# A change to a kernel

A Trainium2 kernel in raw Bass. Each change is traced through the code before it is run; then its result is given, and at the end why.

## The inputs

From the reference program:

~~~python
kernel_name = 'mk_prb_d1_jaxref_r8_70d9e1'
~~~

The reference program's inputs, by name, type and shape:

~~~text
L0_attn_hidden_states: float32 [1, 2048, 256]
L0_attn_Wq: float32 [256, 256]
L0_attn_bq: float32 [256]
L0_attn_Wk: float32 [256, 256]
L0_attn_bk: float32 [256]
L0_attn_Wv: float32 [256, 256]
L0_attn_bv: float32 [256]
L0_attn_Wo: float32 [256, 256]
L0_attn_bo: float32 [256]
L0_ffn_router_w: float32 [8, 256]
L0_ffn_gate_w: float32 [8, 176, 256]
L0_ffn_up_w: float32 [8, 176, 256]
L0_ffn_down_w: float32 [8, 256, 176]
~~~

## The kernel

This version passes the check below. Parts that the changes do not touch are left out, as marked.

~~~python
from contextlib import ExitStack
import concourse.bass as bass
from concourse import mybir
ALU = mybir.AluOpType
ACT = mybir.ActivationFunctionType
AX = mybir.AxisListType
F32 = mybir.dt.float32
BF16 = mybir.dt.bfloat16
F16 = mybir.dt.float16
I32 = mybir.dt.int32
U32 = mybir.dt.uint32
P = 128
S, HID, HEADS = 2048, 256, 16
DH = HID // HEADS
NT = S // P
HC = HID // P
START = -(-S // 10)
RECENT = S // 4
NK = START + RECENT
E, I = 8, 176
IH = I // 2
EPS = 1e-5
SCALE = DH ** -0.5
NSLOT = NT + E - 1
QB = 512
NQB = S // QB
CHUNKS = [(0, P, 0), (P, START - P, 1)] + [
# ... lines 28 to 32 left out
RING = 3
# ... lines 34 to 45 left out
C_ID, C_TRI, C_ONE, C_CNT = 0, P, 2 * P, 3 * P
C_REV = C_CNT + NT
C_SLOT = C_REV + E
C_END = C_SLOT + NSLOT
def layer(nc, x_d, wqk_d, wv_d, wo_d, bqk_d, bvo_d, rt_d, gu_d, dn_d, tab_d, const_d,
          q_dram, k_dram, o_dram, sum_dram, recip_dram, sorted_dram, y_dram, out_d):
    with ExitStack() as ctx:
        def sb(name, shape, dt=F32):
            return ctx.enter_context(nc.sbuf_tensor(name, shape, dt))
        def sem(name):
            return ctx.enter_context(nc.semaphore(name))
# ... lines 57 to 61 left out
        tab = sb("tab", [P, 2, S])
# ... lines 63 to 66 left out
        bqk = sb("bqk", [P, 2 * HC])
        bvo = sb("bvo", [P, 2 * HID])
        const = sb("const", [P, C_END])
        gu = sb("gu", [P, E * HC * 2 * I])
        dn = sb("dn", [IH, E * 2 * HID])
        probs = sb("probs", [P, RING, S])
        rot = probs[:, :, :].rearrange("p r (a n) -> p r a n", a=4)
# ... lines 74 to 78 left out
        o_st = [sb(f"o_st{n}", [P, QB]) for n in range(RING)]
        sum_c = sb("sum_c", [P, RING, NT])
        recip_c = sb("recip_c", [P, RING, NT])
        parts = sb("parts", [P, 2, 3, 2, QB], BF16)
# ... lines 83 to 88 left out
        shift = sb("shift", [P, NT])
        mx = sb("mx", [P, RING, NT])
# ... lines 91 to 110 stand in the diff
        temps = probs[:, :, :].rearrange("p r n -> p (r n)")
        xsT, th, ga, hid, hidT = [], [], [], [], []
        at = 0
        for n in range(2):
            for group, rows, size in ((xsT, P, HC * P), (th, P, I), (ga, P, I), (hid, P, I)):
                group.append(temps[0:rows, at:at + size])
                at += size
            hidT.append(temps[0:IH, at:at + 2 * P] if n == 0 else hidT_1[:])
            at += 2 * P if n == 0 else 0
        logits_T = o_st[0]
        xs = [o_st[n // 2][:, HID * (n % 2):HID * (n % 2) + HID] for n in range(XR)]
        last_recip = o_st[1]
        xn_dram = sorted_dram[0:S, :]
        at_lane = wqk[:, 2:4, :].rearrange("p w n -> p (w n)").bitcast(F16).rearrange("p (t n) -> p t n", t=NT)
# ... lines 125 to 130 stand in the diff
        def bank(n):
            return ps[:, 512 * n:512 * n + 512]
        turned_neg = ps[0:2 * NT, 2048 - P // 2:2048].bitcast(BF16)
        early_turned_neg = ps[0:2 * NT, 4096 - P // 2:4096].bitcast(BF16)
        slot_sums = bank(1)[:, 0:NSLOT]
        ident, tri, ones = (const[:, c:c + P] for c in (C_ID, C_TRI, C_ONE))
        x_in = [sem(f"x_in{g}") for g in range(4)]
        x_first = sem("x_first")
        const_in, wqk_in, tab_in = sem("const_in"), sem("wqk_in"), sem("tab_in")
        wv_in, rt_in, expert_w_in, wo_in = (sem(n) for n in ("wv_in", "rt_in", "expert_w_in", "wo_in"))
        dve_step = sem("dve_step")
        var_ready, std_ready, xn_ready = sem("var_ready"), sem("std_ready"), sem("xn_ready")
        scale_ready, xn_on_act = sem("scale_ready"), sem("xn_on_act")
        last_xnT_ready = sem("last_xnT_ready")
# ... lines 145 to 153 stand in the diff
        parts_stored = [sem(f"parts_stored{n}") for n in range(2)]
        v_in_psum, v_read = sem("v_in_psum"), sem("v_read")
        ones_ready, id16_ready, iota_ready = sem("ones_ready"), sem("id16_ready"), sem("iota_ready")
        lane_ready, slot_ready, slots_summed, token_ready = (
            sem(n) for n in ("lane_ready", "slot_ready", "slots_summed", "token_ready"))
        xn_stored, residual_ready, expert_ready = sem("xn_stored"), sem("residual_ready"), sem("expert_ready")
        xs_in = [sem(f"xs_in{n}") for n in range(XR)]
        ys_stored = [sem(f"ys_stored{n}") for n in range(XR)]
        xs_turned, xsT_ready, gu_done, tanh_done, half_done, hid_done = (
            sem(n) for n in ("xs_turned", "xsT_ready", "gu_done", "tanh_done", "half_done", "hid_done"))
        hid_turned, hidT_ready, down_done, ys_ready = (
            sem(n) for n in ("hid_turned", "hidT_ready", "down_done", "ys_ready"))
        gathered = sem("gathered")
        qk_loaded, v_loaded = sem("qk_loaded"), sem("v_loaded")
        q_late = [sem(f"q_late{b}") for b in range(1, NQB)]
        max_scored, max_reduced = sem("max_scored"), sem("max_reduced")
        neg_hi, neg_ready, neg_turned, neg_copied, neg_loaded = (
            sem(n) for n in ("neg_hi", "neg_ready", "neg_turned", "neg_copied", "neg_loaded"))
        scored, exp_done, pv_done, o_copied, o_stored = (
            sem(n) for n in ("scored", "exp_done", "pv_done", "o_copied", "o_stored"))
        attn_in = [sem(f"attn_in{n}") for n in range(3)]
        last_in = [sem(f"last_in{b}") for b in range(NQB)]
        last_inverted = sem("last_inverted")
        sum_stored, sum_in, recip_done, recip_stored = (
            sem(n) for n in ("sum_stored", "sum_in", "recip_done", "recip_stored"))
        attn_ready, out_proj, y_added, out_ready, out_stored = (
            sem(n) for n in ("attn_ready", "out_proj", "y_added", "out_ready", "out_stored"))
        PROJ = [(0, 0, START, 0), (0, S - RECENT, RECENT, START)] + [
# ... lines 182 to 189 stand in the diff
        V_ORDER = (4, 5, 0, 1, 2, 3)
# ... lines 191 to 206 stand in the diff
            xv = x_d.rearrange("(t p) d -> p t d", p=P)
            sp.dma_start(x_sb[:, 0:2, :], xv[:, 0:2, :]).then_inc(x_first, 16)
            for g in range(4):
                t0 = 4 * g if g else 2
                sp.dma_start(x_sb[:, t0:4 * g + 4, :], xv[:, t0:4 * g + 4, :]).then_inc(x_in[g], 16)
                if g == 1:
                    sp.dma_start(const[:], const_d).then_inc(const_in, 16)
                    sp.dma_start(rt[:], rt_d).then_inc(rt_in, 16)
            sp.dma_start(wqk[:, 0:2, :].rearrange("p w n -> p (w n)"), wqk_d).then_inc(wqk_in, 16)
            sp.dma_start(bqk[:], bqk_d).then_inc(wqk_in, 16)
            sp.dma_start(tab[:].rearrange("p a n -> p (a n)"), tab_d).then_inc(tab_in, 16)
            sp.dma_start(wv[:], wv_d).then_inc(wv_in, 16)
# ... lines 219 to 228 stand in the diff
            for g in range(4):
                sp.wait_ge(xn_ready, g + 1)
# ... lines 231 to 239 stand in the diff
                sp.dma_start(q_op[slot][DH * term:DH * term + DH, c0:c1],
                             q_dram[part, bass.ds(h * DH, DH), c0:c1]).then_inc(done, 16)
            def load_k(h, slot, term):
                part = (0, 1, 2, 0, 1, 0)[term]
                sp.dma_start(k_op[slot][DH * term:DH * term + DH, :],
                             k_dram[part, bass.ds(h * DH, DH), :]).then_inc(qk_loaded, 16)
# ... lines 246 to 252 left out
            def load_q_block(b, done):
                for term in range(6):
                    load_q(0, 0, term, QB * b, QB * b + QB, done)
# ... lines 256 to 264 stand in the diff
                    store_part(u, part)
                if s == 4:
# ... lines 267 to 290 left out
            def store_o(h, slot):
                sp.wait_ge(o_copied, h + 1)
                sp.dma_start(sum_dram[bass.ds(h, 1), :].rearrange("a (b n) -> (a b) n", b=NQB),
                             o_st[slot][DH:P:VW, :]).then_inc(sum_stored, 16)
                for b in range(NQB):
                    sp.dma_start(o_dram[bass.ds(h * DH, DH), QB * b:QB * b + QB],
                                 o_st[slot][VW * b:VW * b + DH, :]).then_inc(o_stored, 16)
# ... lines 298 to 315 left out
            def load_attn(h0, h1, done):
# ... lines 317 to 320 left out
                for h in range(h0, h1):
                    sp.dma_start(recips[h * DH % P:h * DH % P + DH, m, :],
                                 recip_dram[h:h + 1, :].broadcast_to([DH, S])).then_inc(done, 16)
# ... lines 324 to 337 left out
            for b in range(NQB):
                sp.dma_start(attnT[P - DH:P, HC - 1, QB * b:QB * b + QB],
                             o_st[0][VW * b:VW * b + DH, :]).then_inc(last_in[b], 16)
# ... lines 341 to 351 left out
        def _(pool):
            for n in range(RING):
                pool.memset(k_op[n][KR:KM, :], 1.0).then_inc(ones_ready, 1)
                pool.wait_ge(ones_ready, n + 1)
            pool.iota(lane, [[1, P]], base=0, channel_multiplier=0).then_inc(iota_ready, 1)
# ... lines 357 to 362 stand in the diff
                if t >= XR:
                    pool.wait_ge(xs_turned, t - XR + 1)
                pool.indirect_dma_start(
                    out=xs[t % XR], out_offset=None, in_=xn_dram,
                    in_offset=bass.IndirectOffsetOnAxis(ap=token_of[:, t:t + 1], axis=0)
                ).then_inc(xs_in[t % XR], 16)
# ... lines 369 to 381 stand in the diff
                        copy_v(h, h)
            pool.wait_ge(route_ready, 1)
            for n in range(XR):
                pool.wait_ge(ys_stored[n], 16 * len(range(n, NSLOT, XR)))
            for t in range(NT):
                pool.indirect_dma_start(
                    out=y_tok[:, t, :], out_offset=None, in_=y_dram,
                    in_offset=bass.IndirectOffsetOnAxis(ap=row_of[:, t:t + 1], axis=0)
                ).then_inc(gathered, 16)
            pool.wait_ge(wv_in, 32)
            for t in range(NT):
                ins = pool.tensor_tensor(x_sb[:, t, :], x_sb[:, t, :], bvo[:, HID:2 * HID], ALU.add)
# ... lines 394 to 401 left out
        def _(pe):
# ... lines 403 to 434 left out
            for j in range(QB // P):
                ins = pe.transpose(bank(7)[:, P * j:P * j + P], logits_T[:, P * j:P * j + P], ident)
            ins.then_inc(logits_ready, 1)
            def project_v(c):
                rows, tile = CHUNKS[c][1:]
                for m in range(HC):
# ... lines 441 to 462 stand in the diff
            pe.wait_ge(rank_read, 1)
# ... lines 464 to 475 stand in the diff
                if t > 0:
                    pe.wait_ge(xsT_ready, t)
# ... lines 478 to 485 stand in the diff
                for m in range(HC):
                    ins = pe.matmul(bank(b)[:, 0:2 * I], xsT[b][:, P * m:P * m + P],
                                    gu[:, bass.ds(e * (HC * 2 * I) + 2 * I * m, 2 * I)],
# ... lines 489 to 495 stand in the diff
                for m in range(2):
                    ins = pe.matmul(bank(4 + b)[:, 0:HID], hidT[b][:, P * m:P * m + P],
                                    dn[:, bass.ds(e * (2 * HID) + HID * m, HID)],
# ... lines 499 to 520 left out
            def max_tile(h, t, slot):
                pe.wait_ge(max_reduced, h * NT + t - 1)
                at = 1024 * (t % 2)
# ... lines 524 to 527 left out
                for c0, n in ((0, 512), (512, NK - 512)):
                    ins = pe.matmul(ps[:, at + c0:at + c0 + n], q_op[slot][0:KR, P * t:P * t + P],
                                    k_op[slot][0:KR, c0:c0 + n], start=True, stop=True)
                ins.then_inc(max_scored, 1)
            def turn_neg(h, slot, into=turned_neg):
                pe.wait_ge(neg_ready, h + 1)
                pe.transpose(into, neg[:, slot, :], id16[:]).then_inc(neg_turned, 1)
            def expert_step(s):
# ... lines 536 to 541 stand in the diff
                    early_max_tile(before)
                if s + 1 < NSLOT:
                    turn_rows(s + 1)
                if s >= 2:
                    down(s - 2, s % 2, s >= 4)
                if after is not None:
# ... lines 548 to 558 stand in the diff
                if s == 2:
# ... lines 560 to 569 stand in the diff
                if c == 0:
                    pe.wait_ge(v_loaded, h + 1)
                    if not head0:
                        pe.wait_ge(o_copied, h)
                for b in range(NQB):
                    ins = pe.matmul(bank(7)[VW * b:VW * b + VW, :], v_op[slot][0:rows, VW * c:VW * c + VW],
                                    prob[c][0:rows, QB * b:QB * b + QB],
                                    start=c == 0, stop=c == NCH - 1)
                ins.then_inc(pv_done, 1)
            def head_step(h, k, first=False, rest_of_next=True, start_after=True):
                u = j = p = 0
                for what in ORDER:
                    if what == "S":
                        c, b = divmod(u, NQB)
                        c0, rows, _ = CHUNKS[c]
# ... lines 585 to 588 left out
                        pe.matmul(bank(4 + u % RING)[0:rows, :], k_op[k][:, c0:c0 + rows],
                                  q_op[k][:, QB * b:QB * b + QB], start=True, stop=True).then_inc(scored, 1)
# ... lines 591 to 609 left out
            pe.wait_ge(hidT_ready, NSLOT)
            pe.wait_ge(ys_ready, NSLOT)
# ... lines 612 to 635 left out
        def _(dve):
            steps = [0]
            def step(ins):
                steps[0] += 1
                ins.then_inc(dve_step, 1)
            def settle():
                dve.wait_ge(dve_step, steps[0])
            def moments(g):
# ... lines 644 to 652 left out
                settle()
                dve.tensor_scalar(var[:, 4 * g:4 * g + 4], mv[:, 4 * g:4 * g + 4, 1], EPS, None,
                                  ALU.add).then_inc(var_ready, 1)
            def normalize(g):
                dve.wait_ge(std_ready, g + 1)
                step(dve.reciprocal(rstd[:, 4 * g:4 * g + 4], std[:, 4 * g:4 * g + 4]))
                settle()
                dve.scalar_tensor_tensor(shift[:, 4 * g:4 * g + 4], mv[:, 4 * g:4 * g + 4, 0], -1.0,
                                         rstd[:, 4 * g:4 * g + 4], ALU.mult, ALU.mult).then_inc(scale_ready, 1)
                for t in range(4 * g, 4 * g + (2 if g < 3 else 4)):
# ... lines 663 to 670 stand in the diff
                normalize(g - 1)
# ... lines 672 to 677 stand in the diff
            def over_tokens(ap):
                return ap.rearrange("p (a e) -> p a e", a=1).broadcast_to([P, NT, E])
            def over_experts(ap):
                return ap.rearrange("p (t a) -> p t a", a=1).broadcast_to([P, NT, E])
            rev = over_tokens(const[:, C_REV:C_REV + E])
            dve.wait_ge(logits_ready, 1)
            dve.tensor_copy(te["logit"][:].rearrange("p (b j) e -> p j b e", b=NQB),
                            bank(7).rearrange("p (j b w) -> p j b w", b=NQB, w=VW)[:, :, :, 0:E]
                            ).then_inc(logits_read, 1)
            dve.wait_ge(logits_read, 1)
            step(dve.tensor_reduce(tk["top"][:], te["logit"][:], AX.X, ALU.max))
            settle()
            step(dve.tensor_tensor(te["best"][:], te["logit"][:], over_experts(tk["top"][:]), ALU.is_equal))
            settle()
            step(dve.tensor_tensor(te["rev"][:], te["best"][:], rev, ALU.mult))
# ... lines 693 to 741 stand in the diff
                dve.wait_ge(route_ready, 1)
                step(dve.tensor_scalar(row_slot[:], row_of[:], 7, None, ALU.logical_shift_right))
                step(dve.tensor_scalar(row_lane[:], row_of[:], P - 1, None, ALU.bitwise_and))
# ... lines 745 to 767 stand in the diff
                                                              ).broadcast_to([P, NSLOT, E - 1]), ALU.is_le))
                settle()
# ... lines 770 to 803 stand in the diff
                c = V_ORDER[n]
                rows = CHUNKS[c][1]
                dve.wait_ge(v_in_psum, n + 1)
# ... lines 807 to 827 stand in the diff
                dve.tensor_reduce(mx[:, h, t:t + 1], ps[:, EARLY_MAX:EARLY_MAX + NK], AX.X, ALU.max
                                  ).then_inc(max_reduced, 1)
            def reduce_tile(h, t, slot):
                dve.wait_ge(max_scored, h * NT + t + 1)
                at = 1024 * (t % 2)
                dve.tensor_reduce(mx[:, slot, t:t + 1], ps[:, at:at + NK], AX.X, ALU.max
                                  ).then_inc(max_reduced, 1)
            def negate(h, slot):
                dve.wait_ge(max_reduced, (h + 1) * NT)
                dve.tensor_scalar(neg[:, slot, 0:NT], mx[:, slot, :], -1.0, None, ALU.mult
# ... lines 838 to 848 left out
            def expert_step(s):
# ... lines 850 to 855 left out
                if s < NSLOT:
# ... lines 857 to 864 left out
                    dve.scalar_tensor_tensor(hid[b], ga[b], 0.5, bank(b)[:, I:2 * I], ALU.mult, ALU.mult
# ... lines 866 to 868 left out
                if before == NT - 2:
                    negate(0, 0)
# ... lines 871 to 892 stand in the diff
                    dve.wait_ge(recip_stored, h * 16)
                dve.reciprocal(recip_c[:, slot, :], sum_c[:, slot, :]).then_inc(recip_done, 1)
# ... lines 895 to 915 left out
            def divide(m, p0, p1, b, done=None):
                rows = slice(p0, p1)
                cols = slice(QB * b, QB * b + QB)
                ins = dve.tensor_tensor(attnT[rows, m, cols], attnT[rows, m, cols], recips[rows, m, cols],
# ... lines 920 to 927 left out
            for t in range(NT):
                dve.scalar_tensor_tensor(x_sb[:, t, :], y_tok[:, t, :], tk["weight"][:, t:t + 1],
                                         x_sb[:, t, :], ALU.mult, ALU.add).then_inc(y_added, 1)
# ... lines 931 to 936 left out
            dve.reciprocal(last_recip[:], o_st[0][:]).then_inc(last_inverted, 1)
# ... lines 938 to 942 left out
            for pair in range(NT // 2):
                dve.wait_ge(out_proj, pair + 1)
                both = x_sb[:, 2 * pair:2 * pair + 2, :].rearrange("p t d -> p (t d)")
                dve.tensor_tensor(both, bank(pair), both, ALU.add).then_inc(out_ready, 1)
        @block.scalar
        def _(act):
# ... lines 949 to 952 left out
            def copy_xT(pair):
                act.wait_ge(xT_in_psum, pair + 1)
                act.copy(xnT[:, :, 2 * P * pair:2 * P * pair + 2 * P],
                         bank(pair % 4).rearrange("p (m n) -> p m n", m=HC)).then_inc(xnT_ready, 1)
            def normalize(g):
                act.wait_ge(scale_ready, g + 1)
                for t in range(4 * g + 2, 4 * g + 4):
                    ins = act.activation(xn[:, t, :], x_sb[:, t, :], ACT.Identity, bias=shift[:, t:t + 1],
                                         scale=rstd[:, t:t + 1])
# ... lines 962 to 967 left out
                copy_xT(2 * g - 1)
# ... lines 969 to 986 stand in the diff
                if t >= 2:
                    act.wait_ge(gu_done, t - 1)
                act.copy(xsT[b], bank(2)[:, 0:HC * P]).then_inc(xsT_ready, 1)
            def copy_hidden(t):
                act.wait_ge(hid_turned, t + 1)
# ... lines 992 to 999 stand in the diff
                    act.wait_ge(gu_done, s + 1)
# ... lines 1001 to 1008 stand in the diff
                    slot = (s - 2) % XR
                    act.wait_ge(down_done, s - 1)
                    if s - 2 >= XR:
                        act.wait_ge(ys_stored[slot], (s - 2) // XR * 16)
# ... lines 1013 to 1023 stand in the diff
            def copy_o(h, slot):
# ... lines 1025 to 1027 left out
                act.copy(o_st[slot][:], bank(7)).then_inc(o_copied, 1)
            def head_step(h, k, first=False):
                for u in range(UNITS):
                    c, b = divmod(u, NQB)
                    rows = CHUNKS[c][1]
                    if b == 0 and not first:
                        act.wait_ge(pv_done, h * NCH + (c + 1 - NCH))
                    act.wait_ge(scored, h * UNITS + u + 1)
                    act.activation(prob[c][0:rows, QB * b:QB * b + QB], bank(4 + u % RING)[0:rows, :],
                                   ACT.Exp, scale=SCALE).then_inc(exp_done, 1)
# ... lines 1038 to 1047 left out
def _tables():
# ... lines 1049 to 1053 left out
    tab = np.stack([np.tile(cos, (P // (DH // 2), 1)), np.tile(sin, (P // (DH // 2), 1))], axis=1)
    const = np.zeros((P, C_END), f)
# ... lines 1056 to 1062 left out
def kernel(L0_attn_hidden_states, L0_attn_Wq, L0_attn_bq, L0_attn_Wk, L0_attn_bk, L0_attn_Wv, L0_attn_bv,
# ... lines 1064 to 1077 left out
    tab, const = _tables()
# ... lines 1079 to 1093 left out
    ins = [nc.dram_tensor(n, a.shape, F32, kind="ExternalInput").ap() for n, a in arrays.items()]
# ... lines 1095 to 1103 left out
~~~

## The check

Each version is built for the chip and then run in the instruction-level simulator with its race detector on. The run must end, and the outputs must be finite and agree with the reference within bounds. A version can fail by a data race, a semaphore race, a deadlock, NaN or inf, wrong values, a read of memory that it has not written, or a refusal by the build. The simulator fills memory that was never written with NaN and refuses most reads of bytes that still belong to an earlier tile. The race detector takes semaphore waits and drains, with what follows from them, as order. Queue order serves between TensorE's matmuls and transposes, except in the row-tile case below; on another engine it does not order a compute instruction's write after an earlier compute instruction's read, whatever the distance. It also counts as data races, when nothing orders them, two engines on one PSUM bank and 32-partition quadrant, reads included; two matmuls from different row tiles of one tiling mode into one bank and quadrant; and two Pool instructions in which different Q7 cores both read or both write the same 16 partitions, the cores being counted from each operand's start partition. A wait on an engine's compute instruction covers its earlier compute instructions. Most reads of SBUF or PSUM bytes last written under another tensor's name are refused, padding included.

## Change 1, to the kernel above

~~~diff
--- before.py
+++ after.py
@@ -91,20 +91,23 @@
         neg = sb("neg", [P, RING, 2 * NT], BF16)
         neg_row = sb("neg_row", [2 * NT, RING, P], BF16)
         id16 = sb("id16", [P, P], BF16)
-        te = {n: sb("te_" + n, [P, NT, E]) for n in
-              ("logit", "best", "rev", "hot", "gone", "rest", "offs", "rank", "row", "mine")}
+        te = {n: sb("te_" + n, [P, NT, E]) for n in ("logit", "best", "rev", "gone", "rest")}
+        hot, upto, later, row_e, mine = (sb(n, [P, E * NT]) for n in ("hot", "upto", "later", "row_e", "mine"))
+        by_expert = [ap[:].rearrange("p (e t) -> p e t", e=E) for ap in (hot, row_e, mine)]
+        by_token = [ap[:].rearrange("p (e t) -> p t e", e=E) for ap in (hot, row_e, mine)]
         tk = {n: sb("tk_" + n, [P, NT]) for n in
               ("top", "pick", "second", "gap", "ratio", "denom", "weight", "row")}
-        scan = [o_st[1 + n // 2][:, QB // 2 * (n % 2):QB // 2 * (n % 2) + QB // 2].rearrange(
-            "p (e t) -> p e t", e=E) for n in range(4)] + [sb("scan4", [P, E, 2 * NT])]
+        before_me = o_st[2][:, 0:P]
         more = sb("more", [P, E, NT])
-        tiles = [sb(f"tiles{n}", [P, 2 * E]) for n in range(4)]
+        tiles = sb("tiles", [P, E])
+        tiles_upto = sb("tiles_upto", [P, 1 + E])
         first_row = sb("first_row", [P, E])
         past = sb("past", [P, NSLOT, E - 1])
         expert_f = sb("expert_f", [P, NSLOT])
         expert = sb("expert", [P, NSLOT], I32)
         row_of = sb("row_of", [P, NT], U32)
         row_lane, row_slot = (sb(n, [P, NT], U32) for n in ("row_lane", "row_slot"))
+        row_lane_f = sb("row_lane_f", [P, NT])
         token_id = sb("token_id", [P, NT], I32)
         token_of = sb("token_of", [P, NSLOT], U32)
         ys = [sb(f"ys{n}", [P, HID]) for n in range(XR)]
@@ -125,6 +128,7 @@
         in_slot, token_in_slot = (v_op[n][:].bitcast(F16)[:, 0:NT * NSLOT].rearrange("p (t s) -> p t s", t=NT)
                                   for n in range(2))
         lane = v_op[2][:].bitcast(I32)[:, 0:P]
+        lane16 = o_st[2][:].bitcast(F16)[:, 2 * P:3 * P]
         prob = [probs[:, 0, :], dn[:, 0:S], probs[:, 1, :], probs[:, 2, :],
                 wqk[:].rearrange("p w n -> p (w n)"), gu[:, 0:S]]
         ps = ctx.enter_context(nc.psum_tensor("ps", [P, 8 * 512], F32))
@@ -145,9 +149,11 @@
         xT_in_psum, xnT_ready = sem("xT_in_psum"), sem("xnT_ready")
         logits_ready, logits_read = sem("logits_ready"), sem("logits_read")
         logits_T_ready, logits_T_copied = sem("logits_T_ready"), sem("logits_T_copied")
-        hot_ready, rank_ready, rank_read = sem("hot_ready"), sem("rank_ready"), sem("rank_read")
+        hot_ready, rank_ready = sem("hot_ready"), sem("rank_ready")
+        upto_ready, rank_read = sem("upto_ready"), sem("rank_read")
         gap_ready, ratio_ready, route_ready = sem("gap_ready"), sem("ratio_ready"), sem("route_ready")
-        proj_ready, proj_read = sem("proj_ready"), sem("proj_read")
+        proj_ready, proj_read, cos_ready, sin_ready = (
+            sem(n) for n in ("proj_ready", "proj_read", "cos_ready", "sin_ready"))
         turned_ready, hi_ready, rest_ready, mid_ready, lo_ready = (
             sem(n) for n in ("turned_ready", "hi_ready", "rest_ready", "mid_ready", "lo_ready"))
         lo_on_pool = sem("lo_on_pool")
@@ -182,8 +188,7 @@
             (1, QB * b, QB, QB * b) for b in range(NQB)]
         NPROJ = len(PROJ)
         LAST = NPROJ - 1
-        ROT_SLOT = (0, 1, 2, 1, 2, 1)
-        LOW_ON_POOL = (1, 2, 3, 4, 5)
+        ROT_SLOT = (2, 1, 2, 1, 2, 1)
         def proj_bank(u, odd):
             at, n = (256 * odd if u == 0 else 512 * (6 + odd)), PROJ[u][2]
             return ps[:, at:at + n]
@@ -191,16 +196,9 @@
         def v_bank(c):
             at = 512 * (4, 4, 5, 5, 3, 3)[c] + HID * (c % 2)
             return ps[0:CHUNKS[c][1], at:at + HID]
-        def wait_lowest(engine, u):
-            if u in LOW_ON_POOL:
-                engine.wait_ge(lo_on_pool, LOW_ON_POOL.index(u) + 1)
-            else:
-                engine.wait_ge(lo_ready, u + 1 - len([n for n in LOW_ON_POOL if n < u]))
-        def form_lowest(engine, u):
-            n, r = PROJ[u][2], ROT_SLOT[u]
-            engine.wait_ge(mid_ready, u + 1)
-            engine.tensor_tensor(parts[:, u % 2, 2, :, 0:n], rot[:, r, 1:4:2, 0:n], parts[:, u % 2, 1, :, 0:n],
-                                 ALU.subtract).then_inc(lo_on_pool if u in LOW_ON_POOL else lo_ready, 1)
+        def rot_of(u, first):
+            r, n = ROT_SLOT[u], PROJ[u][2]
+            return rot[:, r, first:4:2, 0:n]
         block = ctx.enter_context(nc.Block())
         @block.sync
         def _(sp):
@@ -219,10 +217,7 @@
             sp.dma_start(bvo[:], bvo_d.broadcast_to([P, 2 * HID])).then_inc(wv_in, 16)
             def store_part(u, part):
                 is_q, t0, n, c0 = PROJ[u]
-                if part < 2:
-                    sp.wait_ge((hi_ready, mid_ready)[part], u + 1)
-                else:
-                    wait_lowest(sp, u)
+                sp.wait_ge((hi_ready, mid_ready, lo_ready)[part], u + 1)
                 dst = (q_dram if is_q else k_dram)[part, :, c0:c0 + n].rearrange("(p two) n -> p two n", two=2)
                 sp.dma_start(dst, parts[:, u % 2, part, :, 0:n]).then_inc(parts_stored[u % 2], 16)
             nv = xn_dram.rearrange("(t p) d -> p t d", p=P)
@@ -231,9 +226,8 @@
                 if g < 3:
                     sp.wait_ge(xn_on_act, g + 1)
                 sp.dma_start(nv[:, 4 * g:4 * g + 4, :], xn[:, 4 * g:4 * g + 4, :]).then_inc(xn_stored, 16)
-                if g == 0:
-                    sp.dma_start(gu[:], gu_d).then_inc(expert_w_in, 16)
-                    sp.dma_start(dn[:], dn_d).then_inc(expert_w_in, 16)
+            sp.dma_start(gu[:], gu_d).then_inc(expert_w_in, 16)
+            sp.dma_start(dn[:], dn_d).then_inc(expert_w_in, 16)
             sp.dma_start(wo[:], wo_d).then_inc(wo_in, 16)
             def load_q(h, slot, term, c0=0, c1=S, done=qk_loaded):
                 part = (0, 0, 0, 1, 1, 2)[term]
@@ -256,9 +250,9 @@
             for part in range(3):
                 store_part(0, part)
             store_part(1, 0)
-            STORE_AT = {3: ((1, 1), (2, 0)), 4: ((1, 2),), 5: ((2, 1),), 6: ((2, 2), (3, 0)), 7: ((3, 1),),
-                        8: ((3, 2), (4, 0)), 9: ((4, 1),), 10: ((4, 2), (LAST, 0)), 11: ((LAST, 1),),
-                        12: ((LAST, 2),)}
+            STORE_AT = {2: ((1, 1),), 3: ((1, 2),), 4: ((2, 0),), 5: ((2, 1),), 6: ((2, 2), (3, 0)),
+                        7: ((3, 1),), 8: ((3, 2), (4, 0)), 9: ((4, 1),), 10: ((4, 2), (LAST, 0)),
+                        11: ((LAST, 1),), 12: ((LAST, 2),)}
             for s in range(2, NSLOT):
                 store_ys(s - 2)
                 for u, part in STORE_AT.get(s, ()):
@@ -357,6 +351,8 @@
             pool.wait_ge(iota_ready, 1)
             pool.iota(token_id[:], [[P, NT]], base=0, channel_multiplier=1).then_inc(iota_ready, 1)
             pool.wait_ge(iota_ready, 2)
+            pool.tensor_copy(lane16, lane).then_inc(iota_ready, 1)
+            pool.wait_ge(iota_ready, 3)
             pool.memset(v_all[:], 1.0).then_inc(ones_ready, 1)
             pool.wait_ge(ones_ready, RING + 1)
             def gather(t):
@@ -369,13 +365,18 @@
             def copy_v(h, slot):
                 pool.tensor_copy(v_op[slot][:], v_all[:, bass.ds(h * (NCH * VW), NCH * VW)]
                                  ).then_inc(v_loaded, 1)
-            LOW_AFTER = {7: 1, 8: 2, 10: 3, 12: 4, 14: 5}
+            def form_lowest(u):
+                n = PROJ[u][2]
+                pool.wait_ge(mid_ready, u + 1)
+                pool.tensor_tensor(parts[:, u % 2, 2, :, 0:n], rot_of(u, 1), parts[:, u % 2, 1, :, 0:n],
+                                   ALU.subtract).then_inc(lo_ready, 1)
+            LOW_AFTER = {2: 0, 5: 1, 7: 2, 9: 3, 11: 4, 13: LAST}
             pool.wait_ge(xn_stored, 16 * 4)
             pool.wait_ge(token_ready, 1)
             for t in range(NSLOT):
                 gather(t)
                 if t in LOW_AFTER:
-                    form_lowest(pool, LOW_AFTER[t])
+                    form_lowest(LOW_AFTER[t])
                 if t == 18:
                     pool.wait_ge(v_read, NCH)
                     for h in range(RING):
@@ -441,22 +442,24 @@
                     ins = pe.matmul(v_bank(c), xnT[:, m, P * tile:P * tile + rows],
                                     wv[:, HID * m:HID * m + HID], start=m == 0, stop=m == HC - 1)
                 ins.then_inc(v_in_psum, 1)
-            def project(u):
+            def project(u, odds=(0, 1)):
                 is_q, t0, n, _ = PROJ[u]
-                if u >= 2:
-                    pe.wait_ge(proj_read, 4 * u)
-                for odd in range(2):
+                for odd in odds:
+                    if u >= 2:
+                        pe.wait_ge(proj_read, 2 * (u - 1) + odd + 1)
                     for m in range(HC):
                         ins = pe.matmul(proj_bank(u, odd),
                                         wqk[:, is_q, HID * m + P * odd:HID * m + P * odd + P],
                                         xnT[:, m, t0:t0 + n], start=m == 0, stop=m == HC - 1)
-                ins.then_inc(proj_ready, 1)
+                    ins.then_inc(proj_ready, 1)
             pe.wait_ge(wqk_in, 32)
             project(0)
             pe.wait_ge(hot_ready, 1)
-            hot = te["hot"][:].rearrange("p t e -> p (t e)")
-            pe.matmul(bank(7)[:, 0:NT * E], tri, hot, start=True, stop=True)
-            pe.matmul(bank(7)[:, NT * E:2 * NT * E], ones, hot, start=True, stop=True).then_inc(rank_ready, 1)
+            pe.matmul(bank(7)[:, 0:NT * E], before_me, hot[:], start=True, stop=False)
+            pe.wait_ge(upto_ready, 1)
+            pe.matmul(bank(7)[:, 0:NT * E], ones, upto[:], start=False, stop=True)
+            pe.matmul(bank(7)[:, NT * E:2 * NT * E], ones, upto[:], start=True, stop=True,
+                      skip_group_check=True).then_inc(rank_ready, 1)
             pe.wait_ge(wv_in, 32)
             for c in V_ORDER[:2]:
                 project_v(c)
@@ -464,12 +467,13 @@
             project(1)
             for c in V_ORDER[2:]:
                 project_v(c)
-            pe.wait_ge(lane_ready, 1)
             pe.wait_ge(slot_ready, 1)
             for t in range(NT):
+                pe.wait_ge(lane_ready, t + 1)
                 ins = pe.matmul(slot_sums, at_lane[:, t, :], token_in_slot[:, t, :],
                                 start=t == 0, stop=t == NT - 1)
             ins.then_inc(slots_summed, 1)
+            project(2)
             def turn_rows(t):
                 slot = t % XR
                 pe.wait_ge(xs_in[slot], (t // XR + 1) * 16)
@@ -478,8 +482,11 @@
                 for m in range(HC):
                     ins = pe.transpose(bank(2)[:, P * m:P * m + P], xs[slot][:, P * m:P * m + P], ident)
                 ins.then_inc(xs_turned, 1)
+            expert_of = {}
+            def load_expert(t):
+                expert_of[t] = pe.value_load(expert[0:1, bass.ds(t, 1)], min_val=0, max_val=E - 1)
             def gate_up(t, b, free=True):
-                e = pe.value_load(expert[0:1, bass.ds(t, 1)], min_val=0, max_val=E - 1)
+                e = expert_of[t]
                 pe.wait_ge(xsT_ready, t + 1)
                 if free:
                     pe.wait_ge(hid_done, t - 1)
@@ -489,7 +496,7 @@
                                     start=m == 0, stop=m == HC - 1)
                 ins.then_inc(gu_done, 1)
             def down(t, b, free=True):
-                e = pe.value_load(expert[0:1, bass.ds(t, 1)], min_val=0, max_val=E - 1)
+                e = expert_of.pop(t)
                 pe.wait_ge(hidT_ready, t + 1)
                 if free:
                     pe.wait_ge(ys_ready, t - 1)
@@ -536,6 +543,8 @@
                 before, after = EARLY_AT.get(s, (None, None))
                 if s < NSLOT:
                     gate_up(s, s % 2, s >= 2)
+                if s + 1 < NSLOT:
+                    load_expert(s + 1)
                 if s == TURN_AT:
                     turn_neg(0, 0, early_turned_neg)
                 if before is not None:
@@ -548,11 +557,12 @@
                     early_max_tile(after)
                 if 1 <= s <= NSLOT:
                     turn_hidden(s - 1, (s + 1) % 2)
-            PROJECT_AFTER = {0: 2, 2: 3, 4: 4, 6: 5}
-            pe.wait_ge(proj_read, 4)
+            PROJECT_AFTER = {2: (3, 0), 3: (3, 1), 4: (4, 0), 5: (4, 1), 6: (LAST, 0), 7: (LAST, 1)}
+            pe.wait_ge(proj_read, 2)
             pe.wait_ge(expert_ready, 1)
+            load_expert(0)
+            turn_rows(0)
             pe.wait_ge(expert_w_in, 32)
-            turn_rows(0)
             for s in range(NSLOT + 2):
                 if s == 1:
                     pe.wait_ge(v_read, 2)
@@ -560,10 +570,11 @@
                     pe.wait_ge(v_read, NCH)
                 if s == min(EARLY_AT):
                     pe.wait_ge(qk_loaded, LOADS)
-                    pe.wait_ge(proj_read, 4 * NPROJ)
+                    pe.wait_ge(proj_read, 2 * NPROJ)
                 expert_step(s)
                 if s in PROJECT_AFTER:
-                    project(PROJECT_AFTER[s])
+                    u, odd = PROJECT_AFTER[s]
+                    project(u, (odd,))
             def pv(h, c, slot, head0=False):
                 rows = CHUNKS[c][1]
                 pe.wait_ge(exp_done, h * UNITS + NQB * (c + 1))
@@ -663,8 +674,7 @@
                     ins = dve.tensor_scalar(xn[:, t, :], x_sb[:, t, :], mv[:, t, 0:1], rstd[:, t:t + 1],
                                             ALU.subtract, ALU.mult)
                 ins.then_inc(xn_ready, 1)
-            for s_ in scan + tiles:
-                step(dve.memset(s_[:], 0.0))
+            step(dve.memset(tiles_upto[:], 0.0))
             moments(0)
             for g in range(1, 4):
                 moments(g)
@@ -672,6 +682,11 @@
             normalize(3)
             dve.wait_ge(const_in, 16)
             dve.tensor_copy(id16[:], ident).then_inc(id16_ready, 1)
+            step(dve.tensor_tensor(before_me, tri, ones, ALU.subtract))
+            step(dve.tensor_scalar(later[:].rearrange("p (e t) -> p e t", e=E),
+                                   const[:, C_CNT:C_CNT + NT].rearrange("p (a t) -> p a t", a=1
+                                                                        ).broadcast_to([P, E, NT]),
+                                   0.0, None, ALU.is_gt))
             dve.wait_ge(xT_in_psum, NT // 2)
             dve.tensor_copy(xnT[:, :, S - 2 * P:S], bank(3).rearrange("p (m n) -> p m n", m=HC)
                             ).then_inc(last_xnT_ready, 1)
@@ -693,49 +708,35 @@
             settle()
             step(dve.tensor_reduce(tk["pick"][:], te["rev"][:], AX.X, ALU.max))
             settle()
-            dve.tensor_tensor(te["hot"][:], over_experts(tk["pick"][:]), rev, ALU.is_equal
-                              ).then_inc(hot_ready, 1)
+            settle()
+            dve.tensor_tensor(by_token[0], over_experts(tk["pick"][:]), rev, ALU.is_equal).then_inc(hot_ready, 1)
             dve.wait_ge(hot_ready, 1)
-            step(dve.tensor_scalar(te["gone"][:], te["hot"][:], -3.0e38, None, ALU.mult))
+            dve.tensor_tensor_scan(upto[:], later[:], hot[:], 0.0, ALU.mult, ALU.add).then_inc(upto_ready, 1)
+            step(dve.tensor_scalar(te["gone"][:], by_token[0], -3.0e38, None, ALU.mult))
             settle()
             step(dve.tensor_tensor(te["rest"][:], te["logit"][:], te["gone"][:], ALU.add))
-            settle()
-            step(dve.tensor_reduce(tk["second"][:], te["rest"][:], AX.X, ALU.max))
-            settle()
-            dve.tensor_tensor(tk["gap"][:], tk["second"][:], tk["top"][:], ALU.subtract
-                              ).then_inc(gap_ready, 1)
             def route():
                 dve.wait_ge(rank_ready, 1)
-                counts = bank(7)[:, NT * E:2 * NT * E].rearrange("p (t e) -> p e t", e=E)
-                step(dve.tensor_copy(te["rank"][:].rearrange("p t e -> p (t e)"), bank(7)[:, 0:NT * E]))
-                dve.tensor_copy(scan[0][:, :, NT:2 * NT], counts).then_inc(rank_read, 1)
-                dve.wait_ge(rank_read, 1)
-                settle()
-                for n, shift in enumerate((1, 2, 4, 8)):
-                    step(dve.tensor_tensor(scan[n + 1][:, :, NT:2 * NT], scan[n][:, :, NT:2 * NT],
-                                           scan[n][:, :, NT - shift:2 * NT - shift], ALU.add))
-                    settle()
-                total = scan[4][:, :, 2 * NT - 1:2 * NT]
+                total = bank(7)[:, NT * E:2 * NT * E].rearrange("p (e t) -> p e t", e=E)[:, :, NT - 1:NT]
                 step(dve.tensor_tensor(
                     more[:], total.broadcast_to([P, E, NT]),
                     const[:, C_CNT:C_CNT + NT].rearrange("p (a t) -> p a t", a=1).broadcast_to([P, E, NT]),
                     ALU.is_gt))
                 settle()
-                step(dve.tensor_reduce(tiles[0][:, E:2 * E], more[:], AX.X, ALU.add))
-                settle()
-                for n, shift in enumerate((1, 2, 4)):
-                    step(dve.tensor_tensor(tiles[n + 1][:, E:2 * E], tiles[n][:, E:2 * E],
-                                           tiles[n][:, E - shift:2 * E - shift], ALU.add))
-                    settle()
-                step(dve.tensor_scalar(first_row[:], tiles[3][:, E - 1:2 * E - 1], float(P), None, ALU.mult))
-                step(dve.tensor_tensor(te["offs"][:], scan[4][:, :, NT - 1:2 * NT - 1].rearrange("p e t -> p t e"),
-                                       te["rank"][:], ALU.add))
-                settle()
-                step(dve.tensor_tensor(te["row"][:], te["offs"][:], over_tokens(first_row[:]), ALU.add))
-                settle()
-                step(dve.tensor_tensor(te["mine"][:], te["row"][:], te["hot"][:], ALU.mult))
-                settle()
-                step(dve.tensor_reduce(tk["row"][:], te["mine"][:], AX.X, ALU.add))
+                step(dve.tensor_reduce(tiles[:], more[:], AX.X, ALU.add))
+                settle()
+                step(dve.tensor_tensor_scan(tiles_upto[:, 1:1 + E], ones[:, 0:E], tiles[:], 0.0,
+                                            ALU.mult, ALU.add))
+                settle()
+                step(dve.tensor_scalar(first_row[:], tiles_upto[:, 0:E], float(P), None, ALU.mult))
+                settle()
+                dve.tensor_tensor(by_expert[1], bank(7)[:, 0:NT * E].rearrange("p (e t) -> p e t", e=E),
+                                  first_row[:].rearrange("p (e a) -> p e a", a=1).broadcast_to([P, E, NT]),
+                                  ALU.add).then_inc(rank_read, 1)
+                dve.wait_ge(rank_read, 1)
+                step(dve.tensor_tensor(mine[:], row_e[:], hot[:], ALU.mult))
+                settle()
+                step(dve.tensor_reduce(tk["row"][:], by_token[2], AX.X, ALU.add))
                 settle()
                 dve.tensor_copy(row_of[:], tk["row"][:]).then_inc(route_ready, 1)
             def slot_of_tokens():
@@ -745,23 +746,28 @@
                 settle()
                 def over_slots(ap):
                     return ap.rearrange("p (t a) -> p t a", a=1).broadcast_to([P, NT, NSLOT])
+                step(dve.tensor_copy(row_lane_f[:], row_lane[:]))
                 step(dve.tensor_tensor(
                     in_slot, const[:, C_SLOT:C_SLOT + NSLOT].rearrange("p (a s) -> p a s", a=1
                                                                        ).broadcast_to([P, NT, NSLOT]),
                     over_slots(row_slot[:]), ALU.is_equal))
-                dve.wait_ge(iota_ready, 2)
-                dve.tensor_tensor(
-                    at_lane, lane.rearrange("p (a n) -> p a n", a=1).broadcast_to([P, NT, P]),
-                    row_lane[:].rearrange("p (t a) -> p t a", a=1).broadcast_to([P, NT, P]), ALU.is_equal
-                    ).then_inc(lane_ready, 1)
+                dve.wait_ge(iota_ready, 3)
                 settle()
                 dve.tensor_tensor(token_in_slot, in_slot, over_slots(token_id[:]), ALU.mult
                                   ).then_inc(slot_ready, 1)
+                for t in range(NT):
+                    dve.tensor_scalar(at_lane[:, t, :], lane16, row_lane_f[:, t:t + 1], None, ALU.is_equal
+                                      ).then_inc(lane_ready, 1)
+            def second_best():
+                step(dve.tensor_reduce(tk["second"][:], te["rest"][:], AX.X, ALU.max))
+                settle()
+                dve.tensor_tensor(tk["gap"][:], tk["second"][:], tk["top"][:], ALU.subtract
+                                  ).then_inc(gap_ready, 1)
             def copy_token_of():
                 dve.wait_ge(slots_summed, 1)
                 dve.tensor_copy(token_of[:], slot_sums).then_inc(token_ready, 1)
             def experts():
-                ends = tiles[3][:, E:2 * E - 1].rearrange("p (a e) -> p a e", a=1)
+                ends = tiles_upto[:, 1:E].rearrange("p (a e) -> p a e", a=1)
                 step(dve.tensor_tensor(
                     past[:], ends.broadcast_to([P, NSLOT, E - 1]),
                     const[:, C_SLOT:C_SLOT + NSLOT].rearrange("p (s a) -> p s a", a=1
@@ -770,34 +776,32 @@
                 step(dve.tensor_reduce(expert_f[:], past[:], AX.X, ALU.add))
                 settle()
                 dve.tensor_copy(expert[:], expert_f[:]).then_inc(expert_ready, 1)
+            def weights():
                 dve.wait_ge(ratio_ready, 1)
                 step(dve.tensor_scalar(tk["denom"][:], tk["ratio"][:], 1.0, None, ALU.add))
                 settle()
                 step(dve.reciprocal(tk["weight"][:], tk["denom"][:]))
-            def products(u, first=0, end=4):
-                is_q, t0, n, c0 = PROJ[u]
-                r = ROT_SLOT[u]
-                dve.wait_ge(proj_ready, u + 1)
-                if u >= RING:
-                    wait_lowest(dve, u - 2)
-                for into, odd, fn in ((0, 0, 0), (1, 1, 1), (2, 0, 1), (3, 1, 0))[first:end]:
-                    col = HC * is_q + odd
-                    ins = dve.scalar_tensor_tensor(rot[:, r, into, 0:n], proj_bank(u, odd),
-                                                   bqk[:, col:col + 1], tab[:, fn, t0:t0 + n],
-                                                   ALU.add, ALU.mult)
-                    ins.then_inc(proj_read, 1)
+            def over_odds(u, fn):
+                t0, n = PROJ[u][1:3]
+                return tab[:, fn:fn + 1, t0:t0 + n].broadcast_to([P, 2, n])
+            def times_cos(u):
+                dve.wait_ge(proj_read, 2 * (u + 1))
+                dve.tensor_tensor(rot_of(u, 0), rot_of(u, 1), over_odds(u, 0), ALU.mult).then_inc(cos_ready, 1)
+            def times_sin(u):
+                dve.wait_ge(cos_ready, u + 1)
+                dve.tensor_tensor(rot_of(u, 1), rot_of(u, 1), over_odds(u, 1), ALU.mult).then_inc(sin_ready, 1)
             def turn(u):
                 n, r = PROJ[u][2], ROT_SLOT[u]
-                dve.wait_ge(proj_read, 4 * (u + 1))
-                dve.tensor_tensor(rot[:, r, 0, 0:n], rot[:, r, 0, 0:n], rot[:, r, 1, 0:n], ALU.subtract
+                dve.wait_ge(sin_ready, u + 1)
+                dve.tensor_tensor(rot[:, r, 0, 0:n], rot[:, r, 0, 0:n], rot[:, r, 3, 0:n], ALU.subtract
                                   ).then_inc(turned_ready, 1)
-                dve.tensor_tensor(rot[:, r, 2, 0:n], rot[:, r, 2, 0:n], rot[:, r, 3, 0:n], ALU.add
+                dve.tensor_tensor(rot[:, r, 2, 0:n], rot[:, r, 2, 0:n], rot[:, r, 1, 0:n], ALU.add
                                   ).then_inc(turned_ready, 1)
             def rest(u):
-                n, r = PROJ[u][2], ROT_SLOT[u]
+                n = PROJ[u][2]
                 dve.wait_ge(turned_ready, 2 * (u + 1))
                 dve.wait_ge(hi_ready, u + 1)
-                dve.tensor_tensor(rot[:, r, 1:4:2, 0:n], rot[:, r, 0:4:2, 0:n], parts[:, u % 2, 0, :, 0:n],
+                dve.tensor_tensor(rot_of(u, 1), rot_of(u, 0), parts[:, u % 2, 0, :, 0:n],
                                   ALU.subtract).then_inc(rest_ready, 1)
             v_view = v_all[:].rearrange("p (h c w) -> p h c w", h=HEADS, c=NCH)
             def add_bv(n):
@@ -807,21 +811,20 @@
                 dve.tensor_tensor(v_view[0:rows, :, c, 0:DH], v_bank(c).rearrange("p (h d) -> p h d", h=HEADS),
                                   bvo[0:rows, 0:HID].rearrange("p (h d) -> p h d", h=HEADS),
                                   ALU.add).then_inc(v_read, 1)
-            dve.wait_ge(wqk_in, 32)
+            route()
+            slot_of_tokens()
+            second_best()
+            copy_token_of()
+            experts()
             dve.wait_ge(tab_in, 16)
+            times_cos(0)
+            times_sin(0)
+            turn(0)
             dve.wait_ge(ones_ready, RING + 1)
             dve.wait_ge(wv_in, 32)
-            route()
-            slot_of_tokens()
-            products(0)
-            turn(0)
-            copy_token_of()
-            experts()
-            products(1)
+            times_cos(1)
+            times_sin(1)
             rest(0)
-            form_lowest(dve, 0)
-            for n in range(2):
-                add_bv(n)
             def early_reduce_tile(n):
                 h, t = EARLY_TILES[n]
                 dve.wait_ge(max_scored, n + 1)
@@ -871,22 +874,24 @@
             for s in range(NSLOT):
                 expert_step(s)
                 if s == 0:
+                    turn(1)
+                    for n in range(2):
+                        add_bv(n)
+                elif s == 1:
                     for n in range(2, NCH):
                         add_bv(n)
-                    turn(1)
-                elif s == 1:
-                    products(2)
+                    rest(1)
+                    weights()
                 elif s == 2:
-                    rest(1)
-                    turn(2)
-                elif s in (3, 5, 7):
-                    products(s // 2 + 2, 0, 2)
-                    rest(s // 2 + 1)
-                elif s in (4, 6, 8):
-                    products(s // 2 + 1, 2, 4)
-                    turn(s // 2 + 1)
-                elif s == 9:
-                    rest(LAST)
+                    times_cos(2)
+                    times_sin(2)
+                elif s in (3, 5, 7, 9):
+                    turn((s + 1) // 2)
+                elif s in (4, 6, 8, 10):
+                    rest(s // 2)
+                    if s < 10:
+                        times_cos(s // 2 + 1)
+                        times_sin(s // 2 + 1)
             def invert(h, slot):
                 dve.wait_ge(sum_in, (h + 1) * 16)
                 if not (isinstance(h, int) and h == 0):
@@ -969,18 +974,25 @@
             copy_xT(6)
             act.wait_ge(logits_T_ready, 1)
             act.copy(logits_T[:], bank(4)).then_inc(logits_T_copied, 1)
-            act.wait_ge(gap_ready, 1)
-            act.activation(tk["ratio"][:], tk["gap"][:], ACT.Exp).then_inc(ratio_ready, 1)
+            act.wait_ge(wqk_in, 32)
+            def biased(u, odd):
+                is_q, _, n, _ = PROJ[u]
+                col = HC * is_q + odd
+                act.wait_ge(proj_ready, 2 * u + odd + 1)
+                if u >= 2:
+                    act.wait_ge(lo_ready, u - 1)
+                act.activation(rot[:, ROT_SLOT[u], 1 + 2 * odd, 0:n], proj_bank(u, odd), ACT.Identity,
+                               bias=bqk[:, col:col + 1], scale=1.0).then_inc(proj_read, 1)
             def highest(u):
-                n, r = PROJ[u][2], ROT_SLOT[u]
+                n = PROJ[u][2]
                 act.wait_ge(turned_ready, 2 * (u + 1))
                 if u >= 2:
                     act.wait_ge(parts_stored[u % 2], 48 * (u // 2))
-                act.copy(parts[:, u % 2, 0, :, 0:n], rot[:, r, 0:4:2, 0:n]).then_inc(hi_ready, 1)
+                act.copy(parts[:, u % 2, 0, :, 0:n], rot_of(u, 0)).then_inc(hi_ready, 1)
             def middle(u):
-                n, r = PROJ[u][2], ROT_SLOT[u]
+                n = PROJ[u][2]
                 act.wait_ge(rest_ready, u + 1)
-                act.copy(parts[:, u % 2, 1, :, 0:n], rot[:, r, 1:4:2, 0:n]).then_inc(mid_ready, 1)
+                act.copy(parts[:, u % 2, 1, :, 0:n], rot_of(u, 1)).then_inc(mid_ready, 1)
             def copy_rows(t):
                 b = t % 2
                 act.wait_ge(xs_turned, t + 1)
@@ -992,8 +1004,9 @@
                 if t >= 2:
                     act.wait_ge(down_done, t - 1)
                 act.copy(hidT[t % 2], bank(3)[0:IH, 0:2 * P]).then_inc(hidT_ready, 1)
+            BIASED_AT = {0: 2, 3: 3, 5: 4, 7: LAST}
             HIGH_AT = {0: 1, 3: 2, 5: 3, 7: 4, 9: LAST}
-            MID_AT = {2: 1, 4: 2, 6: 3, 8: 4, 10: LAST}
+            MID_AT = {1: 1, 4: 2, 6: 3, 8: 4, 10: LAST}
             def expert_step(s):
                 b = s % 2
                 if s < NSLOT:
@@ -1001,8 +1014,6 @@
                     if s >= 2:
                         act.wait_ge(half_done, s - 1)
                     act.activation(th[b], bank(b)[:, 0:I], ACT.Tanh, scale=0.5).then_inc(tanh_done, 1)
-                if s in HIGH_AT:
-                    highest(HIGH_AT[s])
                 if s + 1 < NSLOT:
                     copy_rows(s + 1)
                 if s >= 2:
@@ -1013,11 +1024,20 @@
                     act.copy(ys[slot][:], bank(4 + b)[:, 0:HID]).then_inc(ys_ready, 1)
                 if 1 <= s <= NSLOT:
                     copy_hidden(s - 1)
+                if s in HIGH_AT:
+                    highest(HIGH_AT[s])
                 if s in MID_AT:
                     middle(MID_AT[s])
+                if s in BIASED_AT:
+                    for odd in range(2):
+                        biased(BIASED_AT[s], odd)
+            for u in range(2):
+                for odd in range(2):
+                    biased(u, odd)
+            act.wait_ge(gap_ready, 1)
+            act.activation(tk["ratio"][:], tk["gap"][:], ACT.Exp).then_inc(ratio_ready, 1)
             highest(0)
             middle(0)
-            wait_lowest(act, 0)
             copy_rows(0)
             for s in range(NSLOT + 2):
                 expert_step(s)
~~~

### Trace

1. The diff, in order.
 - Buffers: `hot, upto, later, row_e, mine` are [P,128] and replace `te` entries. `before_me` and `lane16` live in `o_st[2]`; `tiles`, `tiles_upto`, `row_lane_f` are new.
 - Semaphores: `upto_ready`, `cos_ready`, `sin_ready` are added. `ROT_SLOT` becomes (2,1,2,1,2,1), and all lowest terms go to Pool on `lo_ready`.
 - SP: the `gu`/`dn` loads move after the xn stores; `STORE_AT` is re-timed.
 - Pool: `lane16` copy, `iota_ready` 3, new `LOW_AFTER`.
 - PE: `project` takes `odds` and increments `proj_ready` per odd. The rank matmuls accumulate in bank 7, `lane_ready` is waited per tile, `project(2)` comes early, expert registers are loaded one step ahead.
 - DVE: scans replace shifted adds; `products` becomes `times_cos`/`times_sin`; `turn`, `rest`, `add_bv` are re-timed.
 - ACT: `biased` evacuates projections from PSUM with the bias and increments `proj_read`; `highest`/`middle` are re-timed.

2. Is the ranking still right? `upto` is a running sum over t with `later` 0 at t=0, so it restarts per expert. `ones` over `upto` gives the inclusive count up to tile t; `tri - ones` over `hot` subtracts tile t's count and adds the in-tile rank. The sum equals the old offset plus rank. `tiles_upto[:, 0:E]` is the exclusive sum with column 0 from the memset, and `[:, 1:E]` the inclusive ends. Values agree.

3. Bank 7 for the ranks. The third matmul's `start=True` clears bits after the first group has finished, so the data stays. `project(1)` writes banks 6 and 7 after `pe.wait_ge(rank_read, 1)`, and `rank_read` now sits on the DVE read of columns 0:128, behind the read of `total`. Ordered.

4. `o_st[2]`: `before_me` covers bytes 0..511, `lane16` f16 columns 256..383, bytes 512..767. They are disjoint. Gathers that may reuse those bytes follow `token_ready`, which follows `slots_summed`, which follows the rank matmuls and every `lane_ready`. DVE reads `lane16` after `iota_ready` 3, and `row_lane_f` after `settle()`. Both have their writer ahead.

5. Rotation algebra. `biased` writes indices 1 (even) and 3 (odd). Cos fills 0 and 2, sin rewrites 1 and 3 in place after `cos_ready`. `turn` makes 0 = e·cos − o·sin and 2 = o·cos + e·sin. Correct. Slot 0 of `probs` holds `temps` up to column 1824, and rot now avoids it.

6. Now the PSUM side of a projection. For u=0, `at, n = (256 * odd if u == 0 else 512 * (6 + odd)), PROJ[u][2]` with n = START = 205. Odd 0 occupies columns 0..204 and odd 1 columns 256..460. Bank 0 is columns 0..511, so both halves are in bank 0, over all four quadrants.

7. What does PE signal for them? In `project(0)` the odd=0 pass issues two matmuls and `ins.then_inc(proj_ready, 1)` takes the semaphore to 1. The odd=1 pass then issues two more into the same bank and takes it to 2. For u=0 no wait stands between the passes, since `if u >= 2` is false.

8. What does ACT wait for? `biased(0, 0)` runs `act.wait_ge(proj_ready, 2 * u + odd + 1)`, that is 1, then reads `proj_bank(0, 0)` in bank 0. Value 1 arrives when only the odd=0 matmuls are complete, so the odd=1 matmuls may be writing bank 0 during the read.

9. Can another ACT wait supply the missing order? Before it come `act.wait_ge(logits_T_ready, 1)`, the bank 4 copy, and `act.wait_ge(wqk_in, 32)`. The logits matmuls are issued on PE before `project(0)`, and `wqk_in` is a DMA count. Neither follows the odd=1 matmuls. The `gap_ready` wait comes after the biased calls. In the reverse direction, PE has no wait on `proj_read` until u=2. So neither side waits for the other.

10. Do disjoint columns excuse it? The Trainium skill's PSUM page says TensorE writing while ScalarE reads one bank and quadrant is a collision even at disjoint columns, and the check counts it as a data race. The former code incremented once, after both halves, and its consumer waited for that.

11. The other projections: for u≥1 odd 0 is bank 6 and odd 1 is bank 7, so the per-odd count is safe. `project(2)` waits for `proj_read` 3, then 4, which are the ACT reads of banks 6 and 7 for u=1. `project(3, odd)` after s=2 and s=3 waits for 5 and 6, given at ACT step 0.

12. Cycles across engines. ACT step 0 ends in `biased(2)`, needing `lo_ready` 1 (Pool after gather 2, with `mid_ready` 1 already given) and `proj_ready` 6 (issued before the experts). Step 3 needs `lo_ready` 2 and `proj_ready` 8, the latter after PE s=3; that PE step needs `xsT_ready` 4, `hid_done` 3 and `hidT_ready` 2 from ACT/DVE step 2. Step 7 needs `lo_ready` 4, after gather 9 and `mid_ready` 4 from step 6. No loop shows.

13. Parts buffers: `highest(4)` waits for `parts_stored[0]` ≥ 96, from stores (2,0), (2,1), (2,2) at SP s=4..6, needing `ys_ready` up to 5, given at ACT step 6. Reuse is covered, since store (u,2) waits for `lo_ready`. `biased(u)` waits for `lo_ready` u−1, which frees the rot slot.

14. Bank 3: `add_bv` of the first two chunks has moved behind DVE step 0. PE waits for `v_read` 2 at s=1 before `turn_hidden(0)`, and DVE step 0 needs only `gate_up(0)`. DVE has already passed `slots_summed`, so its reads follow all V matmuls.

15. Weighing: value tracing, slot reuse and progress hold on the printed lines. The one fault is ACT reading bank 0 at `proj_ready` 1 while PE writes the other half of bank 0. It occurs early, and no wait orders it on any schedule. The forecast is a data race report on that PSUM bank.

Verdict before the run: it fails with a data race (chance of passing: 4 in 100).

### Result

The version failed with a data race.

~~~text
PsumBankConflict: PSUM bank conflict (core 0): Activation READ(ps) and the earlier PE WRITE(ps) both use PSUM bank 0, partitions 0-31, and nothing orders them: the earlier instruction is PE instruction #48 and engine Activation is only synchronized with PE instructions through #46.
Prior Instruction I-879 :  PE Matmult out=[dt.float32@ps_set+256:[[4096, 128], [1, 205]]] in=[dt.float32@xnT_set+2048:[[4096, 128], [1, 205]], dt.float32@wqk_set+384:[[2048, 128], [1, 128]]] start_tensor_calc=False stop_tensor_calc=True tile_size=(128, 128) tile_position=(0, 0)  update:S[proj_ready]++1
Current Instruction I-4242 : ACT Activation wait:S[proj_ready]>=1 out=[dt.float32@probs_set+4608:[[6144, 128], [1, 205]]] in=[dt.float32@ps_set:[[4096, 128], [1, 205]], dt.float32@bqk_set:[[4, 128], [1, 1]], 1, 0] func=ActivationFunctionType.Identity  update:S[proj_read]++1
~~~

## Trying a fix

Steps 6 to 9 found this fault. The read waits for `S[proj_ready]>=1`, which reaches PE only through #46; the write at `ps_set+256` is #48, the second half in bank 0. For u=0 both reads need `proj_ready` 2; later halves have separate banks.

~~~diff
--- before.py
+++ after.py
@@ -979,5 +979,5 @@
                 is_q, _, n, _ = PROJ[u]
                 col = HC * is_q + odd
-                act.wait_ge(proj_ready, 2 * u + odd + 1)
+                act.wait_ge(proj_ready, max(2, 2 * u + odd + 1))
                 if u >= 2:
                     act.wait_ge(lo_ready, u - 1)
~~~

The floor of 2 puts both ACT reads of bank 0 behind all four matmuls of `project(0)`; every other call already waits for 2 or more. PE reaches 2 without any `proj_read`, so no cycle arises, and no count or space changes. `gate_up(0)` still follows both reads through `proj_read`. The remaining risk is a second fault in the large retimed schedule, though its rotation slots, banks and parts buffers trace as ordered. Chance of passing: 86 in 100.

The patched version passed the check.

The run confirms the missing wait as the fault, though the patched version was not run on a chip. The patch cures it: both reads of bank 0 now follow all four matmuls of `project(0)`. It gives up the overlap of the first read with the second half's matmuls, for projection 0 only. Another place to mend is `proj_bank`, by giving that second half a free bank.

## Why change 1 failed

The deciding rule stands in the stated check and on the Trainium skill's PSUM page: a TensorE write and a ScalarE read on one bank and quadrant collide even at disjoint columns. By that page a chip that overlaps them raises `PSUM_COLLISION`, and the reader mostly gets wrong data, so it can be harmed too (not run).

The trace in hindsight. The forecast was right. Steps 6 to 10 decided it, and they hold.

Recounted: columns 0..204 and 256..460; `temps` ending at 1824; waits of 3 and 4 for `project(2)`, 5 and 6 for `project(3, odd)`; `proj_ready` 6 and 8; `lo_ready` 4 at step 7; `parts_stored` 96.

Step 2's restart per expert rests on the left-out fill of `C_CNT`, `hid_done` 3 in step 12 on the left-out `turn_hidden`, and `ys_ready` 5 in step 13 on the left-out `store_ys`. The patched version's pass bears out the closed doubts on values, `o_st[2]`, bank 3 and progress.

To carry over. When a change splits one completion count into one per part so that another engine can start early, check that the parts lie in different PSUM banks (or quadrants), or that waits keep each read apart from the writes of the other parts; disjoint columns of one bank are not enough.
